# Causal attention, layer norms and a top-two routed expert feed-forward layer

A Trainium2 kernel in raw Bass, and a series of changes to it. Each change is traced through the code, then its result is given.

The kernel normalizes the input chunk by chunk, projects it to queries, keys and values, and stores three-part bfloat16 splits of queries and keys to `qk_d`. Sixteen groups of four heads then run through units of scores, maxima, exponentials and value products, spread over the tensor, vector, scalar and pool engines, with the first 40 units overlapped with the projection. Two further layer norms and a router follow; `store_x2` writes the normalized tokens from `yx` to `x2_d`, and tokens are ranked per expert with matmuls into `bk(3)` and placed into expert tiles with matmuls into `bk(7)`. A later loop over 71 expert tiles gathers tokens, copies that expert's weights into `w1`, and runs two products with a Gelu between them. Every cross-engine order is a hand-written semaphore count, and PSUM banks and SBUF bytes are reused between phases under those counts.

## The inputs

The reference program's inputs, by name, type and shape:

~~~text
L0_attn_content: float32 [4, 1024, 256]
L0_attn_Wq: float32 [256, 256]
L0_attn_Wk: float32 [256, 256]
L0_attn_Wv: float32 [256, 256]
L0_ffn_router_w: float32 [256, 8]
L0_ffn_w_fc: float32 [8, 256, 1024]
L0_ffn_w_proj: float32 [8, 1024, 256]
~~~

## The kernel

This version passes the check below. Parts that the changes do not touch are left out, as marked.

~~~python
import concourse.bass as bass
from concourse import mybir
from contextlib import ExitStack
def sandwich(nc, x_d, wq_d, wk_d, wv_d, router_d, wfc_d, wproj_d, out_d):
    F32, BF16, I32, U32 = mybir.dt.float32, mybir.dt.bfloat16, mybir.dt.int32, mybir.dt.uint32
    ACT = mybir.ActivationFunctionType
    ALU = mybir.AluOpType
    AX = mybir.AxisListType
    ds = bass.ds
    P = 128
    NB, N, D = x_d.shape
    H, DH = 16, D // 16
    KC = D // P
    QT = N // P
    NH = NB * H
    TT = NB * QT
    E, _, FF = wfc_d.shape
    FC = FF // P
    TOPK = 2
    NT = TT * TOPK + E - 1
    NTOK = NB * N
    CT = 512
    TPC = CT // P
    CPB = N // CT
    TERMS = 6
    SROWS = TERMS * DH
    Q_SCALE = DH ** -0.5
    EPS = 1e-5
    WSTEP = KC * FF
    assert WSTEP == FC * D and CPB == 2 and N == 1024
    qk_d = nc.dram_tensor("qk_parts", [2, 3, NB * D, N], BF16, kind="Internal").ap()
    DG = D + 2
    x2_d = nc.dram_tensor("expert_in", [NTOK + P, DG], F32, kind="Internal").ap()
    ys_d = nc.dram_tensor("expert_out", [NTOK + P, D], F32, kind="Internal").ap()
# ... lines 35 to 39 left out
    with ctx:
        def sb(name, shape, dt=F32):
            return ctx.enter_context(nc.sbuf_tensor(name, shape, dt))
        def sem(name):
            return ctx.enter_context(nc.semaphore(name))
# ... lines 45 to 48 left out
        KB = 256
        GH = 4
        NSL = 3
        VW = DH + 1
        GQK = GH * 2 * KB
# ... lines 54 to 59 left out
        NPR = TOPK * TT
        PCE, HSL = 8, 3
# ... lines 62 to 68 left out
        NET = 3
# ... lines 70 to 119 left out
        TE = TPC * E
# ... lines 121 to 164 left out
        def piece(n):
            nonlocal o
            o += n
            return ym[:, o - n:o]
# ... lines 169 to 176 left out
        ps = ctx.enter_context(nc.psum_tensor("ps", [P, 8, 512], F32))
        def bk(i):
            return ps[:, i, :]
# ... lines 180 to 277 left out
        U = GH * QT
        NGR = NH // GH
        MROW = 96
        MR = 3 * QT
        assert SROWS == MROW and N == 1024 and NGR == 16 and QT == 8
        HQ = QT // 2
        HALVES = (1, 0)
        BURSTS = tuple((i, 1) for i in range(QT)) + tuple((i, 0) for i in range(HQ))
        NBU = len(BURSTS)
        NCH = (NBU + HQ) * GH
        LAG_M, LAG_E, LAG_B = 9, 10, 9
        NPC = 1
        def diagonal(b):
            i, hf = BURSTS[b]
            return hf == i // 4
        def upper(b):
            i, hf = BURSTS[b]
            return min(max((i + 1) * P - hf * 512, 0), 512)
        NDG = sum(diagonal(b) for b in range(NBU))
        BURST_IN_8 = (4, 7, 9)
        at_chunk = [U + LAG_B + U * c // NCH for c in range(NCH)]
        def chunk_of(b, hl):
            n = GH * b + hl
            return 4 * (n // 3) + n % 3
        def is_corner(c):
            return c % 4 == 3
# ... lines 304 to 310 left out
        def segments(b, piece):
            up = upper(b)
            out = [("n", 0, up)] if up else []
            if up < 512:
                out.append(("v", up, 512))
            if diagonal(b):
                out.append(("d", up - P, up))
            return out
# ... lines 319 to 321 left out
        AT_VH = U - 2
        def due(at, k):
            return [(n, x // U) for n, x in enumerate(at) if x % U == k]
        assert U * 2 == NCH
        LAST_RING = (4, 5, 1, 2)
        def ebank(c, g):
            if isinstance(g, int) and g == NGR - 1:
                return LAST_RING[c % 4]
            return 4 + c % 2
        def live(p, back):
            return not isinstance(p, int) or 0 <= p - back < NGR
        begins = [min(b for b in range(NBU) if BURSTS[b][1] == hf) for hf in HALVES]
        pv0 = [at_piece[NPC * b] for b in begins]
        M_HALF = (0, 1, 1, 1)
        M_BEFORE_PV = (GH + 1, 2 * GH)
        M_AFTER_NORM = (2, 2, 2, 3)
# ... lines 338 to 341 left out
        G = TT // TPC
        ORDER = (0, 1, 2, 3, 4, 5, 7, 6)
        FIRST_LN, NPAIR = 6, NGR - 6
        FOURS = (5, 7, 6)
        IN_TAIL = 6
        def x2_done(g):
            return 2 * (g + 1) if 2 * g + 1 < NPAIR else NPAIR + 1 + FOURS.index(g)
        def ln_live(p):
            return not isinstance(p, int) or FIRST_LN <= p < NGR
        STEADY = {7: ("bn_y", 0), 8: ("bn_y", 1), 9: ("var_y", 0), 13: ("add", 0), 17: ("add", 1),
                  18: ("bn_x", 0), 19: ("bn_x", 1), 20: ("var_x", 0), 24: ("scale", 0), 26: ("scale", 1)}
        ROOT_Y, ROOT_X = 10, 21
# ... lines 354 to 364 left out
        at_place = [x + 11 for x in at_first]
        assert FIRST_LN == 2 * NSL and 2 * NPAIR == FOURS[0] * TPC and max(at_place) < at_norm[1]
        def tail(at, p, k):
            if not isinstance(p, int) or p < NGR:
                return []
            return [n for n, x in enumerate(at) if x == U * (p - NGR) + k]
        def x_bank(i, kc):
            return 0 if i < IN_TAIL or kc == 0 else 4
        LG0 = (TT + 1) * E
        def lg_at(i):
            return (3, LG0 + TE * i) if i < G - 1 else (5, 0)
        assert LG0 + TE * (G - 1) <= 512
        CRT, CRP = 5, 2
        NCONST = 22
        NZERO = 7
        def wait_pos(eng, s, v):
            if isinstance(v, int) and v <= 0:
                return
            eng.wait_ge(s, v)
        NC = NB * CPB
        UNIT0, PER = 3, 8
        PRO = PER * (NC - UNIT0)
        assert U < PRO <= U + LAG_B
        def early(c, pos):
            n = PER * (c - UNIT0) + pos
            return [divmod(n, U)] if n >= 0 else []
# ... lines 391 to 399 left out
        Q_TERMS, K_TERMS = (0, 1, 2, 0, 1, 0), (0, 0, 0, 1, 1, 2)
        def load_side(eng, g, u, ty):
            dst, terms = ((qs[u], Q_TERMS), (ks[u], K_TERMS))[ty]
            for r, part in enumerate(terms):
                eng.dma_start(dst[r * DH:(r + 1) * DH, :, :],
                              qk_d[ty, part, ds(g * (GH * DH), GH * DH), :].rearrange("(h d) n -> d h n", d=DH))\
                   .then_inc(s_ld[u], 16)
        def turn_bank(hl, g):
            return 7 if isinstance(g, int) and g == 0 else 6 + HALVES[M_HALF[hl]]
        @block.sync
        def _(sp):
            for s in range(CPB):
                sp.dma_start(xc[s], x_t[:, s * TPC:(s + 1) * TPC, :]).then_inc(s_x[s], 16)
            for w, src in enumerate((wq_d, wk_d, wv_d)):
                sp.dma_start(wqkv[:, w], src.rearrange("(k p) d -> p k d", p=P)).then_inc(s_w, 16)
            def store_parts(c, g):
                b, cc = divmod(c, CPB)
                sp.wait_ge(s_p3, 4 * c + g + 1)
                ty, cg = divmod(g, KC)
                sp.dma_start(qk_d[ty, :, b * D + cg * P:b * D + (cg + 1) * P, cc * CT:(cc + 1) * CT]
                             .rearrange("s r t -> r s t"), parts[(4 * c + g) % 8]).then_inc(s_st[(4 * c + g) % 8], 16)
            def load_chunk(c):
                sp.wait_ge(s_xt, KC * (c - 1))
                sp.dma_start(xc[c % 2], x_t[:, c * TPC:(c + 1) * TPC, :]).then_inc(s_x[c % 2], 16)
            def load_group(g, u):
                for ty in range(2):
                    load_side(sp, g, u, ty)
            assert NGR // NB >= NSL
            load_chunk(2)
            for c in range(NC):
                for g in range(4):
                    if g == 2 and c + 3 < NC:
                        load_chunk(c + 3)
                    store_parts(c, g)
                if c == CPB - 1:
                    for n in (0, 1, 4, 5):
                        sp.wait_ge(s_st[n], 16)
                    load_side(sp, 0, 0, 0)
                elif c in (3, 5):
                    load_group((c - 1) // 2, (c - 1) // 2)
            for n in range(8):
                sp.wait_ge(s_st[n], 16 * NC // 2)
            sp.wait_ge(s_ve, 2 * NB * CPB)
            sp.dma_start(x1[:, :, :], x_t).then_inc(s_xin, 16)
            sp.wait_ge(s_zero, NZERO)
            sp.dma_start(router[:, :, 0:E], router_d.rearrange("(k p) e -> p k e", p=P)).then_inc(s_rw, 16)
            for c in range(3):
                n = (TT + 1) // 3
                sp.dma_start(ys_t[:, n * c:n * (c + 1), :], zero.unsqueeze(1).to_broadcast([P, n, D])).then_inc(s_ysz, 16)
            sp.dma_start(x2_d[NTOK:NTOK + P, 0:D], zero).then_inc(s_ysz, 16)
            sp.dma_start(x2_d[NTOK:NTOK + P, D:DG], zero[:, 0:2]).then_inc(s_ysz, 16)
            wfc_v = wfc_d.rearrange("e (k p) f -> p (e k) f", p=P)
            wfc_s = wfc[:, :].rearrange("p (c f) -> p c f", f=FF)
            def load_wfc(c):
                sp.dma_start(wfc_s[:, c:c + 1, :], wfc_v[:, c:c + 1, :]).then_inc(s_wfc, 16)
            with sp.Fori(0, (NGR - 1 - NSL) // NSL) as r:
                for u in range(NSL):
# ... lines 457 to 460 left out
            def load_wproj(e):
                sp.dma_start(arena[:, e * WSTEP:(e + 1) * WSTEP].rearrange("p (c d) -> p c d", c=FC),
                             wproj_d[e].rearrange("(c p) d -> p c d", p=P)).then_inc(s_wp, 16)
            assert (NGR - 3) % NSL == 1 and (NGR - 2) % NSL == 2 and (NGR - 1) % NSL == 0 and a0 == 4 * WSTEP
            def store_x2(i):
                g = ORDER[i]
                sp.wait_ge(s_x2, x2_done(g))
                sp.dma_start(x2_t[:, g * TPC:(g + 1) * TPC, 0:D], yx[:, g * TPC:(g + 1) * TPC, :]).then_inc(s_x2w[i], 16)
            def store_gate(i):
                g = ORDER[i]
                sp.wait_ge(s_gt, i + 1)
                sp.dma_start(x2_t[:, g * TPC:(g + 1) * TPC, D:DG], gate[:, g * TPC:(g + 1) * TPC, :]).then_inc(s_gw, 16)
# ... lines 473 to 497 left out
            for g in range(TT // TPC):
                sp.wait_ge(s_add, x2_done(g))
                sp.dma_start(out_t[:, g * TPC:(g + 1) * TPC, :], x1[:, g * TPC:(g + 1) * TPC, :]).then_inc(s_x1o, 16)
            for s in range(2):
# ... lines 502 to 506 left out
        def _(pool):
# ... lines 508 to 513 left out
            pool.memset(tle[:, :, :], float(P)).then_inc(s_const, 1)
            pool.memset(ones[:, :], 1.0).then_inc(s_const, 1)
            pool.memset(causal[:, :], 1.0).then_inc(s_const, 1)
            pool.memset(identb[:, :], 0.0).then_inc(s_const, 1)
            pool.memset(dmask[:, :], 0.0).then_inc(s_const, 1)
            pool.memset(zero8[:, :], 0.0).then_inc(s_const, 1)
# ... lines 520 to 526 left out
            pool.iota(iota_l[:, :], [[1, P]], base=0, channel_multiplier=0,
                      allow_small_or_imprecise_dtypes=True).then_inc(s_zero, 1)
            pool.iota(pcol[:, :], [[0, 1]], base=0, channel_multiplier=1,
                      allow_small_or_imprecise_dtypes=True).then_inc(s_zero, 1)
            pool.iota(trash[:, :], [[0, 1]], base=NTOK + P, channel_multiplier=1,
                      allow_small_or_imprecise_dtypes=True).then_inc(s_zero, 1)
            pool.iota(iota_e[:, :], [[1, E]], base=0, channel_multiplier=0,
                      allow_small_or_imprecise_dtypes=True).then_inc(s_const, 1)
            pool.iota(thr[:, :], [[P, TT]], base=0, channel_multiplier=0,
                      allow_small_or_imprecise_dtypes=True).then_inc(s_const, 1)
            pool.iota(iota_c[:, :], [[P, NT]], base=0, channel_multiplier=0,
                      allow_small_or_imprecise_dtypes=True).then_inc(s_const, 1)
            pool.wait_ge(s_const, NCONST - 6)
            pool.affine_select(out=lower[:, :], in_=lower[:, :], compare_op=ALU.is_gt, fill=0.0,
# ... lines 541 to 553 left out
            def split(n):
                pool.wait_ge(s_p2, n + 1)
                pool.tensor_tensor(parts[n % 8][:, 2, :], resid[n % 2], parts[n % 8][:, 1, :],
                                   ALU.subtract).then_inc(s_p3, 1)
            pool.wait_ge(s_const, NCONST)
            def root_y(m, n):
                pool.wait_ge(s_vary, m + 1)
                pool.tensor_tensor(rstd[:, 0, 0:n], mv[:, 0, 0:n, 1], mhalf[:, 0:n], ALU.pow).then_inc(s_rsy, 1)
                pool.wait_ge(s_rsy, m + 1)
            def root_x(m, n):
                pool.wait_ge(s_varx, m + 1)
                pool.tensor_tensor(rstd[:, 1, 0:n], mv[:, 1, 0:n, 1], mhalf[:, 0:n], ALU.pow).then_inc(s_rsx, 1)
                pool.wait_ge(s_rsx, m + 1)
            pool.wait_ge(s_zero, NZERO)
            def body(p, u, units=range(U)):
                for k in units:
# ... lines 570 to 595 left out
                    if k == AT_VH and live(p, 0):
                        if isinstance(p, int) and p <= 1:
                            pool.wait_ge(s_ve, 2 * CPB if p == 0 else 2 * NC)
                        wait_pos(pool, s_pv, NBU * (p - 2))
                        pool.tensor_copy(vh[u][:, :, :, 0:DH].rearrange("p h i d -> p (h i) d"),
# ... lines 601 to 619 left out
                    for n in tail(at_root_x, p, k):
                        root_x(NPAIR + n, TPC)
            for c in range(NC):
                for pos in range(PER):
                    if pos == 0 and c:
                        split(4 * c - 1)
                    if pos in (3, 5):
# ... lines 627 to 629 left out
                    if pos == 7:
                        split(4 * c + 2)
            split(4 * NC - 1)
            groups(pool, body)
            root_y(NPAIR + 2, TPC)
            root_x(NPAIR + 2, TPC)
            def gather(t):
                if t >= 2:
                    pool.wait_ge(s_me, t - 1)
                pool.indirect_dma_start(out=xslot[t % 2], out_offset=None, in_=x2_d,
                                        in_offset=bass.IndirectOffsetOnAxis(ap=tok[:, t:t + 1], axis=0))\
                    .then_inc(s_xs[t % 2], 16)
# ... lines 642 to 649 left out
            for i in range(G):
                pool.wait_ge(s_x2w[i], 16)
            pool.wait_ge(s_gw, 16 * G)
            pool.wait_ge(s_ysz, 16 * 5)
# ... lines 654 to 666 left out
        def _(act):
            act.wait_ge(s_zero, 1)
            nc.scalar.activation(warm[:, 0:1], cst0[:, 0:1], ACT.Sqrt).then_inc(s_warm, 1)
            def root_c(n, s):
                act.wait_ge(s_var, n + 1)
                nc.scalar.activation(std[:, s, :], mv[:, s, :, 1], ACT.Sqrt).then_inc(s_std, 1)
            def apply_c(n, s):
                act.wait_ge(s_bias, n + 1)
                for t in range(TPC):
                    ins = nc.scalar.activation(xc[s][:, t, :], xc[s][:, t, :], ACT.Identity,
                                               scale=rstd[:, s, t:t + 1], bias=negm[:, s, t:t + 1])
                ins.then_inc(s_xn, 1)
            def copy_xn(n, s, kc):
                act.wait_ge(s_xt, KC * n + kc + 1)
                wait_pos(act, s_qk, 4 * (n - 1))
                nc.scalar.copy(xnT[s][:, kc, :], bk(6 + kc)).then_inc(s_xtc, 1)
            def part0(n):
                g = n % 4
                act.wait_ge(s_qk, n + 1)
                wait_pos(act, s_st[n % 8], 16 * (n // 8))
                nc.scalar.mul(parts[n % 8][:, 0, :], bk(4 + g % 2), Q_SCALE if g < KC else 1.0).then_inc(s_p1, 1)
            def part1(n):
                act.wait_ge(s_res, n + 1)
                nc.scalar.copy(parts[n % 8][:, 1, :], resid[n % 2]).then_inc(s_p2, 1)
            def values(c, j):
                act.wait_ge(s_v, 2 * c + j + 1)
                for t in range(2):
                    i = TPC * (c % CPB) + 2 * j + t
                    dst = v_sb.rearrange("p (b h i d) -> p b h i d", b=NB, h=H, i=QT)[:, c // CPB, :, i, :]
                    ins = nc.scalar.copy(dst, bk(6 + j)[:, t * D:(t + 1) * D].rearrange("p (h d) -> p h d", h=H))
                ins.then_inc(s_ve, 1)
            def exp_gate(i):
                g = ORDER[i]
                act.wait_ge(s_d2, i + 1)
                nc.scalar.activation(gtmp[:, g * TPC:(g + 1) * TPC], gtmp[:, g * TPC:(g + 1) * TPC],
                                     ACT.Exp).then_inc(s_ex2, 1)
            def copy_x2(i, kc):
                act.wait_ge(s_x2t, KC * i + kc + 1)
                nc.scalar.copy(x2T[:, kc, :], bk(x_bank(i, kc))).then_inc(s_x2e, 1)
            def copy_l(i):
                if i == 0:
                    act.wait_ge(s_ysz, 16 * 5)
                act.wait_ge(s_lt, i + 1)
                nc.scalar.copy(lgT[:, :], bk(0)[:, 0:P]).then_inc(s_lc, 1)
# ... lines 711 to 745 left out
            root_c(1, 1)
            for c in range(NC):
                for pos in range(PER):
                    if pos == 0:
# ... lines 750 to 765 left out
                    elif pos == 5:
                        if c + 1 < NC:
                            copy_xn(c + 1, (c + 1) % 2, 1)
                        if c == CPB:
                            for n in (2, 3, 6, 7):
                                act.wait_ge(s_st[n], 16)
                            load_side(act, 0, 0, 1)
                    elif pos == 6:
# ... lines 774 to 796 left out
            def mix(t, s):
                for hf in range(2):
                    act.wait_ge(s_fc, 2 * t + hf + 1)
                    wait_pos(act, s_pr, t - 1)
                    nc.scalar.activation(hidT[s][:, 4 * hf:4 * hf + 4, :],
                                         bk(1 + hf).rearrange("p (c t) -> p c t", c=4), ACT.Gelu).then_inc(s_ge, 1)
# ... lines 803 to 812 left out
            def root_y(q):
                act.wait_ge(s_var3, q + 1)
                nc.scalar.activation(std[:, q % 2, :], mv[:, q % 2, :, 1], ACT.Sqrt).then_inc(s_std3, 1)
            def apply_y(q):
                act.wait_ge(s_nm, q + 1)
                for t in range(TPC):
                    ins = nc.scalar.activation(yv[:, q * TPC + t, :], yv[:, q * TPC + t, :], ACT.Identity,
                                               scale=rstd[:, q % 2, t:t + 1], bias=negm[:, q % 2, t:t + 1])
                ins.then_inc(s_ap, 1)
# ... lines 822 to 826 left out
        def _(pe):
# ... lines 828 to 858 left out
            def chunk(p, u, c, back):
# ... lines 860 to 866 left out
                if is_corner(c):
                    hl, i = divmod(c // 4, HQ)
                    nc.tensor.matmul(bk(ebank(c, g)), qs[v][0:MROW + MR, hl, i * P:(i + 1) * P],
                                     ks[v][0:MROW + MR, hl, 512:1024], start=True, stop=True).then_inc(s_ST, 1)
                    return
                b, hl = divmod(3 * (c // 4) + c % 4, GH)
# ... lines 873 to 875 left out
                nc.tensor.matmul(bk(ebank(c, g)), ks[v][0:MROW + MR, hl, i * P:(i + 1) * P],
                                 qs[v][0:MROW + MR, hl, hf * 512:(hf + 1) * 512],
                                 start=True, stop=True).then_inc(s_ST, 1)
            def pieces(p, u, k):
                for n, back in due(at_piece, k):
# ... lines 881 to 884 left out
                    et, out = et_sb[b % NET], bk(6 + hf)
                    if isinstance(g, int) and g == 0 and n == 0:
                        pe.wait_ge(s_poz, 1)
                    if b == 0 and piece == 0:
                        pe.wait_ge(s_vc, g + 1)
                    if i == 0 and piece == 0:
                        j = HALVES.index(hf)
                        wait_pos(pe, s_norm, 2 * (g - 1) + (j + 1))
                        pe.wait_ge(s_mtc, min(GH * g + M_BEFORE_PV[j], NH) if isinstance(g, int) else
                                   GH * g + M_BEFORE_PV[j])
                    if piece == 0:
                        pe.wait_ge(s_expB, NCH * g + (chunk_of(b, GH - 1) + 1))
                    for n, (kind, q0, q1) in enumerate(segments(b, piece)):
                        if kind == "d":
                            pe.wait_ge(s_mask, NDG * g + sum(diagonal(x) for x in range(b + 1)))
                        for hl in range(GH):
                            rows, lhs, rhs = {
                                "v": (VW, vh[v][:, hl, i, :], et[:, hl, q0:q1]),
                                "n": (VW, vone[:, :], et[:, hl, q0:q1]),
                                "d": (DH, vh[v][:, hl, i, 0:DH], md_sb[b % NET][:, hl, :])}[kind]
                            ins = nc.tensor.matmul(out[32 * hl:32 * hl + rows, q0:q1], lhs, rhs,
                                                   start=(i == 0 and piece == 0 and n == 0), stop=False, skip_group_check=True)
                    if piece == NPC - 1:
                        ins.then_inc(s_pv, 1)
            def turn_x(i, kc):
                if i == 0 and kc == 0:
                    pe.wait_ge(s_max, QT * NH)
                pe.wait_ge(s_x2, x2_done(ORDER[i]))
                if x_bank(i, kc) == 0:
                    if kc == 0:
                        wait_pos(pe, s_lc, i)
                    wait_pos(pe, s_x2e, KC * i + kc if i <= IN_TAIL else KC * (i - 1) + 1)
                else:
                    pe.wait_ge(s_expB, NCH * NGR)
                    if i > IN_TAIL:
                        pe.wait_ge(s_x2e, KC * i)
                for t in range(TPC):
                    ins = nc.tensor.transpose(bk(x_bank(i, kc))[:, t * P:(t + 1) * P],
                                              yx[:, ORDER[i] * TPC + t, kc * P:(kc + 1) * P], ident[:, :])
                ins.then_inc(s_x2t, 1)
            def logits(i):
                if i == 0:
                    pe.wait_ge(s_rw, 16)
                pe.wait_ge(s_x2e, KC * (i + 1))
                for kc in range(KC):
                    for t in range(TPC):
                        ins = nc.tensor.matmul(bk(0)[32 * t:32 * t + 32, 0:P], router[:, kc, :], x2T[:, kc, t * P:(t + 1) * P],
                                               start=(kc == 0), stop=(kc == KC - 1), skip_group_check=True)
                ins.then_inc(s_lt, 1)
            def turn_back(i):
                bank, c0 = lg_at(i)
                pe.wait_ge(s_bz, 1)
                if i:
                    pe.wait_ge(s_rp, CRP * (i - 1) + 1)
                pe.wait_ge(s_lc, i + 1)
                nc.tensor.matmul(bk(bank)[:, c0:c0 + TE], lgT[:, :],
                                 ident[:, :].rearrange("p (t w) -> p t w", w=32)[:, :, 0:E],
                                 start=(bank != 3), stop=True, skip_group_check=True).then_inc(s_lg, 1)
            rank = bk(3)[:, 0:(TT + 1) * E].rearrange("p (t e) -> p t e", e=E)
            def count(g):
                pe.wait_ge(s_oh, g + 1)
                wait_pos(pe, s_rp, CRP * (g - 1) + 1 if g else 0)
                nc.tensor.matmul(rank[:, g * TPC:(g + 1) * TPC, :], lower[:, :], oh_bf[:, g * TPC:(g + 1) * TPC, :],
                                 start=False, stop=False, skip_group_check=True)
                for t in range(g * TPC, (g + 1) * TPC):
                    ins = nc.tensor.matmul(rank[:, t + 1:TT + 1, :], ones[:, :],
                                           oh_bf[:, t, :].unsqueeze(1).to_broadcast([P, TT - t, E]),
                                           start=False, stop=(t == TT - 1), skip_group_check=True)
                ins.then_inc(s_rank, 1)
            def body(p, u, units=range(U)):
                for k in units:
                    for g in tail(at_count, p, k):
                        count(g)
                    for n in tail(at_turn_x, p, k):
# ... lines 959 to 963 left out
                    for j, back in due(at_turn, k):
# ... lines 965 to 968 left out
                        for t in range(HQ):
                            ins = nc.tensor.transpose(bk(6 + hf)[:, t * P:(t + 1) * P],
                                                      po_sb[:, (HQ * hf + t) * P:(HQ * hf + t + 1) * P], ident[:, :])
                        ins.then_inc(s_T4, 1)
                    pieces(p, u, k)
                    todo = due(at_chunk, k)
                    chunk(p, u, *todo[0])
                    if live(p, 0):
                        hl, i = divmod(k, QT)
                        if k == 0:
                            pe.wait_ge(s_ld[u], 16 * 2 * TERMS * ((p - u) // NSL + 1) if isinstance(p, int) else
                                       (16 * 2 * TERMS // NSL) * (p + (NSL - u)))
                        wait_pos(pe, s_max, U * p + k - 1)
                        for hf in range(2):
                            ins = nc.tensor.matmul(bk(2 * (k % 2) + hf), qs[u][0:SROWS, hl, i * P:(i + 1) * P],
                                                   ks[u][0:SROWS, hl, hf * 512:(hf + 1) * 512], start=True, stop=True)
                        ins.then_inc(s_S, 1)
                    for hl, back in due(at_m, k):
                        if not live(p, back):
                            continue
                        h = GH * (p - back) + hl
                        if isinstance(p, int) and h == GH:
                            pe.wait_ge(s_poz, 1)
                        pe.wait_ge(s_sp, 4 * h + 4)
                        turned[0] += 1
                        past = p - M_AFTER_NORM[hl]
                        wait_pos(pe, s_norm, 2 * past + (M_HALF[hl] + 1) if not isinstance(p, int) or past >= 0 else 0)
                        nc.tensor.matmul(bk(turn_bank(hl, p - back))[MROW:MROW + MR, 0:P],
                                         mparts[:, hl % 2].rearrange("p s i -> p (s i)"), identb[:, :],
                                         start=True, stop=True).then_inc(s_mtp, 1)
                    for c, back in todo[1:]:
                        chunk(p, u, c, back)
            for kc in range(KC):
                turn(0, 0, kc)
            pe.wait_ge(s_const, NCONST)
            for c in range(NC):
                for pos in range(PER):
                    if pos in (0, 2):
                        keys(4 * c + pos // 2)
                    elif pos in (1, 3):
                        values(c, pos // 2)
                    elif pos in (6, 7):
                        keys(4 * c + pos - 4)
                    elif c + 1 < NC:
                        turn(c + 1, (c + 1) % 2, pos - 4)
                    for p, k in early(c, pos):
                        body(p, p % NSL, (k,))
            pe.wait_ge(s_res, 4 * NC)
            pe.wait_ge(s_ones, NSL)
            groups(pe, body)
            pe.wait_ge(s_expB, NCH * NGR)
            pe.wait_ge(s_norm, 2 * NGR)
            for i in range(IN_TAIL, G):
                for kc in range(KC):
                    turn_x(i, kc)
                logits(i)
                turn_back(i)
                count(i)
            for q in range(NPR // PCE):
                if q == 0:
                    pe.wait_ge(s_lo1, G)
                pe.wait_ge(s_hip, q + 1)
                for n in range(PCE):
                    j, tt = divmod(q * PCE + n, TT)
                    ins = nc.tensor.matmul(bk(7)[:, 0:2 * NT], lo1[:, ORDER.index(tt // TPC), j, tt % TPC, :],
                                           hi1[q % HSL][:, n, :, :].rearrange("p v c -> p (v c)"),
                                           start=(q == 0 and n == 0), stop=(q * PCE + n == NPR - 1),
                                           skip_group_check=True)
                ins.then_inc(s_inv, 1)
            pe.wait_ge(s_tab, 1)
            def transpose_x(t, s):
                pe.wait_ge(s_xs[s], 16 * (t // 2 + 1) if isinstance(t, int) else t * 8 + 8 * (2 - s))
                wait_pos(pe, s_me, t)
                for kc in range(KC):
                    ins = nc.tensor.transpose(bk(0)[:, kc * P:(kc + 1) * P], xslot[s][:, kc * P:(kc + 1) * P],
                                              ident[:, :])
                ins.then_inc(s_mt, 1)
            def first_product(t, s):
                pe.wait_ge(s_w1, t + 1)
                pe.wait_ge(s_me, t + 1)
                for hf in range(2):
                    wait_pos(pe, s_ge, 2 * t + hf - 1)
                    for c in range(4):
                        for kc in range(KC):
                            ins = nc.tensor.matmul(bk(1 + hf)[:, c * P:(c + 1) * P],
                                                   w1[s][:, kc * FF + (4 * hf + c) * P:kc * FF + (4 * hf + c + 1) * P], xsT[:, kc, :],
                                                   start=(kc == 0), stop=(kc == KC - 1), skip_group_check=True)
                    ins.then_inc(s_fc, 1)
            def second_product(t, s, off):
                if isinstance(t, int) and t == 0:
                    pe.wait_ge(s_wp, 16 * E)
                wait_pos(pe, s_yo, t - 1)
                for c in range(FC):
                    if c % 4 == 0:
                        pe.wait_ge(s_ge, 2 * t + c // 4 + 1)
                    ins = nc.tensor.matmul(bk(5 + s)[:, 0:D], hidT[s][:, c, :], arena[:, ds(off + c * D, D)],
                                           start=(c == 0), stop=(c == FC - 1))
                ins.then_inc(s_pr, 1)
            def expert(t):
                return pe.value_load(tab[0:1, ds(t, 1)], min_val=0, max_val=(E - 1) * WSTEP)
            def step(t, s, first=False, last=False):
                if not last:
                    first_product(t, s)
                    if not (isinstance(t, int) and t == NT - 1):
                        transpose_x(t + 1, 1 - s)
                if not first:
                    second_product(t - 1, 1 - s, expert(t - 1))
            transpose_x(0, 0)
            step(0, 0, first=True)
            step(1, 1)
            step(2, 0)
# ... lines 1080 to 1083 left out
            for t in range(2 * NL2 + 3, NT):
                step(t, t % 2)
            step(NT, NT % 2, last=True)
        @block.vector
        def _(dve):
# ... lines 1089 to 1097 left out
            CH = 2 * TPC + 1
            def stats_c(n, s, have):
                dve.wait_ge(s_x[s], have)
                ln_stats([xc[s][:, t, :] for t in range(TPC)], s, TPC, s_bn, CH * n, s_var)
            def bias_c(n, s):
                dve.wait_ge(s_std, n + 1)
                nc.vector.reciprocal(rstd[:, s, :], std[:, s, :]).then_inc(s_bn, 1)
                dve.wait_ge(s_bn, CH * (n + 1))
                nc.vector.scalar_tensor_tensor(out=negm[:, s, :], in0=mv[:, s, :, 0], scalar=-1.0, in1=rstd[:, s, :],
                                               op0=ALU.mult, op1=ALU.mult).then_inc(s_bias, 1)
            def rest(n):
                g = n % 4
                dve.wait_ge(s_p1, n + 1)
                wait_pos(dve, s_p3, n - 1)
                nc.vector.scalar_tensor_tensor(out=resid[g % 2], in0=bk(4 + g % 2),
                                               scalar=Q_SCALE if g < KC else 1.0, in1=parts[n % 8][:, 0, :],
                                               op0=ALU.mult, op1=ALU.subtract).then_inc(s_res, 1)
# ... lines 1115 to 1142 left out
            def place(i):
# ... lines 1144 to 1159 left out
                if i == 0:
                    dve.wait_ge(s_zero, NZERO)
                dve.wait_ge(s_x2w[i // 2], 16)
                dve.wait_ge(s_lo, 3 * i + 3)
                for j in range(TOPK):
# ... lines 1165 to 1177 left out
            def tile(buf, t):
                return buf[:, ds(t, 1), :]
            def bn_y(t, j):
                nc.vector.bn_stats(stats[:, 0, j, :], tile(yx, t)).then_inc(s_bny, 1)
            def bn_x(t, j):
                nc.vector.bn_stats(stats[:, 1, j, :], tile(x1, t)).then_inc(s_bnx, 1)
            def var_y(c0, n):
                dve.wait_ge(s_bny, c0 + n)
                nc.vector.memset(pause[:, :], 0.0)
                for j in range(n):
                    nc.vector.bn_aggr(mv[:, 0, j, :], stats[:, 0, j, :]).then_inc(s_bny, 1)
                dve.wait_ge(s_bny, c0 + 2 * n)
                nc.vector.tensor_scalar(mv[:, 0, 0:n, 1], mv[:, 0, 0:n, 1], EPS, None, ALU.add).then_inc(s_vary, 1)
            def var_x(c0, n):
                dve.wait_ge(s_bnx, c0 + n)
                nc.vector.memset(pause[:, :], 0.0)
                for j in range(n):
                    nc.vector.bn_aggr(mv[:, 1, j, :], stats[:, 1, j, :]).then_inc(s_bnx, 1)
                dve.wait_ge(s_bnx, c0 + 2 * n)
                nc.vector.tensor_scalar(mv[:, 1, 0:n, 1], mv[:, 1, 0:n, 1], EPS, None, ALU.add).then_inc(s_varx, 1)
            def add(t, j):
                return nc.vector.scalar_tensor_tensor(out=tile(x1, t), in0=tile(yx, t), scalar=rstd[:, 0, j:j + 1],
                                                      in1=tile(x1, t), op0=ALU.mult, op1=ALU.add)
            def keep_shift(t, n):
                nc.vector.tensor_tensor(shift[:, ds(t, n)], mv[:, 0, 0:n, 0], rstd[:, 0, 0:n], ALU.mult).then_inc(s_shift, 1)
            def scale(t, j):
                return nc.vector.tensor_scalar(tile(yx, t), tile(x1, t), mv[:, 1, j, 0:1], rstd[:, 1, j:j + 1],
                                               ALU.subtract, ALU.mult)
            def steady(p, k):
# ... lines 1207 to 1216 left out
                elif step == "add":
# ... lines 1218 to 1221 left out
                    else:
                        add(t0 + 1, 1).then_inc(s_add, 1)
                        keep_shift(t0, 2)
                elif step == "bn_x":
                    if j == 0:
                        dve.wait_ge(s_add, m + 1)
                        nc.vector.memset(pause[:, :], 0.0)
                    bn_x(t0 + j, j)
# ... lines 1230 to 1236 left out
            def four_bn_y(n):
                dve.wait_ge(s_norm, 2 * (NGR - GH) if n == 0 else 2 * NGR - 1 if n == 1 else 2 * NGR)
                for j in range(TPC):
                    bn_y(TPC * FOURS[n] + j, j)
            def four_add(n):
                dve.wait_ge(s_rsy, NPAIR + n + 1)
                for j in range(TPC):
                    ins = add(TPC * FOURS[n] + j, j)
                ins.then_inc(s_add, 1)
                keep_shift(TPC * FOURS[n], TPC)
            def four_bn_x(n):
                dve.wait_ge(s_add, NPAIR + n + 1)
                for j in range(TPC):
                    bn_x(TPC * FOURS[n] + j, j)
            def four_scale(n):
                dve.wait_ge(s_rsx, NPAIR + n + 1)
                for j in range(TPC):
                    ins = scale(TPC * FOURS[n] + j, j)
                ins.then_inc(s_x2, 1)
            def four_c0(n):
                return 4 * NPAIR + 2 * TPC * n
            def body(p, u, units=range(U)):
                for k in units:
# ... lines 1260 to 1278 left out
                    if live(p, 0):
# ... lines 1280 to 1283 left out
                        nc.vector.tensor_reduce(negmax[:, hl % 2, i:i + 1], ps[:, 2 * (k % 2):2 * (k % 2) + 2, :],
                                                AX.XY, ALU.max, negate=True).then_inc(s_max, 1)
                    if ln_live(p) and k in STEADY:
                        steady(p, k)
# ... lines 1288 to 1337 left out
            rest(4 * NC - 1)
            dve.wait_ge(s_ve, 2 * NC)
            dve.wait_ge(s_mtc, GH)
            nc.vector.memset(ps[:, 6:8, :], 0.0).then_inc(s_poz, 1)
            groups(dve, body)
            four_bn_y(2)
# ... lines 1344 to 1352 left out
            def link(ins):
                n_r[0] += 1
                ins.then_inc(s_r, 1)
                dve.wait_ge(s_r, n_r[0])
            dve.wait_ge(s_rank, G)
            link(nc.vector.tensor_copy(cnt[:, :], rank[:, TT, :]))
# ... lines 1359 to 1367 left out
            for j in range(TOPK):
                ins = nc.vector.tensor_tensor(tmp[:, j], oh[:, j], base[:, :].unsqueeze(1).to_broadcast([P, TT, E]),
                                              ALU.mult)
            nc.vector.tensor_tensor(posf[:, :, :], posf[:, :, :], lof[:, :, :], ALU.subtract)
# ... lines 1372 to 1377 left out
            def hot(q):
                if q == 0:
                    for i in (4, 5):
                        dve.wait_ge(s_x2w[i], 16)
                wait_pos(dve, s_inv, q - HSL + 1)
                nc.vector.tensor_tensor(hi1[q % HSL][:, :, 1, :],
                                        colf_n[:, q * PCE:(q + 1) * PCE].unsqueeze(2).to_broadcast([P, PCE, NT]),
                                        iota_c[:, :].unsqueeze(1).to_broadcast([P, PCE, NT]),
                                        ALU.is_equal).then_inc(s_hi, 1)
            for q in range(NPR // PCE):
# ... lines 1388 to 1399 left out
            nc.vector.tensor_tensor(tok[:, :], df, dpad, ALU.add).then_inc(s_tok, 1)
            link(nc.vector.tensor_tensor(tmp_n[:, :, :], endt[0:1, :].unsqueeze(1).to_broadcast([1, NT, E]),
                                         iota_c[0:1, :].unsqueeze(2).to_broadcast([1, NT, E]), ALU.is_le))
            link(nc.vector.tensor_reduce(tabf[:, :], tmp_n[:, :, :], AX.X, ALU.add))
            link(nc.vector.tensor_scalar(tabf[:, :], tabf[:, :], float(E - 1), float(WSTEP), ALU.min, ALU.mult))
            nc.vector.tensor_copy(tab[:, :], tabf[:, :]).then_inc(s_tab, 1)
            def copy_w(t, s):
                wait_pos(dve, s_fc, 2 * t - 2)
                off = dve.value_load(tab[0:1, ds(t, 1)], min_val=0, max_val=(E - 1) * WSTEP)
                nc.vector.tensor_copy(w1[s], wfc[:, ds(off, WSTEP)]).then_inc(s_w1, 1)
            def copy_x(t, s):
                dve.wait_ge(s_mt, t + 1)
                nc.vector.scalar_tensor_tensor(out=gsel[:, ds(t, 1)], in0=xslot[s][:, D + 1:D + 2],
                                               scalar=jsel[:, ds(t, 1)], in1=xslot[s][:, D:D + 1],
                                               op0=ALU.mult, op1=ALU.add).then_inc(s_gs, 1)
                wait_pos(dve, s_fc, 2 * t)
                nc.vector.tensor_copy(xsT[:, :, :], bk(0)[:, 0:KC * P].rearrange("p (k t) -> p k t", k=KC))\
                  .then_inc(s_me, 1)
            def copy_y(t, s):
                dve.wait_ge(s_pr, t + 1)
                if not isinstance(t, int) or t >= 2:
                    dve.wait_ge(s_ys[s], 16 * (t // 2) if isinstance(t, int) else 8 * t - 8 * s)
                dve.wait_ge(s_gs, t + 1)
                nc.vector.tensor_scalar(yslot[s], bk(5 + s)[:, 0:D], gsel[:, ds(t, 1)], None, ALU.mult).then_inc(s_yo, 1)
            def mix(t, s):
                if not isinstance(t, int) or t < NT - 1:
                    if not isinstance(t, int) or t:
                        copy_w(t + 1, 1 - s)
                    copy_x(t + 1, 1 - s)
                if not isinstance(t, int) or t >= 1:
                    copy_y(t - 1, 1 - s)
            dve.wait_ge(s_tab, 1)
            dve.wait_ge(s_wfc, 16 * E * KC)
            copy_w(0, 0)
            for i in (6, 7):
                dve.wait_ge(s_x2w[i], 16)
            copy_w(1, 1)
            copy_x(0, 0)
            mix(0, 0)
            mix(1, 1)
            mix(2, 0)
            NL3 = (NT - 4) // 2
            with dve.Fori(0, NL3) as q:
                mix(2 * q + 3, 1)
                mix(2 * q + 4, 0)
            for t in range(2 * NL3 + 3, NT + 1):
                mix(t, t % 2)
            NQ, CF = TT // TPC, 2 * TPC
            def spread(q):
                dve.wait_ge(s_yl[q], 16)
                for t in range(TPC):
# ... lines 1451 to 1473 left out
_INS = ['L0_attn_content', 'L0_attn_Wq', 'L0_attn_Wk', 'L0_attn_Wv', 'L0_ffn_router_w', 'L0_ffn_w_fc', 'L0_ffn_w_proj']
def kernel(**inputs):
# ... lines 1476 to 1481 left out
    for name in _INS:
        a = _np.ascontiguousarray(inputs[name])
        arrays[f"in_{name}"] = a
        args.append(nc.dram_tensor(f"in_{name}", a.shape, _mybir.dt.from_np(a.dtype), kind="ExternalInput").ap())
    shape = inputs[_INS[0]].shape
    args.append(nc.dram_tensor("out_0", shape, _mybir.dt.float32, kind="ExternalOutput").ap())
# ... lines 1488 to 1491 left out
~~~

## The check

Each version is built for the chip and then run in the instruction-level simulator with its race detector on. The run must end, and the outputs must be finite and agree with the reference within bounds. A version can fail by a data race (a PSUM bank conflict among them), a semaphore race, a deadlock, NaN or inf, wrong values, a read of memory that it has not written, or a refusal by the build. The simulator fills memory that was never written with NaN and refuses most reads of bytes that still belong to an earlier tile.

## Change 1, to the kernel above

~~~diff
--- before.py
+++ after.py
@@ -940,6 +940,9 @@
                 nc.tensor.matmul(bk(bank)[:, c0:c0 + TE], lgT[:, :],
                                  ident[:, :].rearrange("p (t w) -> p t w", w=32)[:, :, 0:E],
                                  start=(bank != 3), stop=True, skip_group_check=True).then_inc(s_lg, 1)
+            def keep_clock(n):
+                for _ in range(n):
+                    nc.tensor.matmul(bk(1), ones[:, :], identb[:, :].unsqueeze(1).to_broadcast([P, 4, P]), start=True, stop=True)
             rank = bk(3)[:, 0:(TT + 1) * E].rearrange("p (t e) -> p t e", e=E)
             def count(g):
                 pe.wait_ge(s_oh, g + 1)
@@ -1019,11 +1022,16 @@
             pe.wait_ge(s_expB, NCH * NGR)
             pe.wait_ge(s_norm, 2 * NGR)
             for i in range(IN_TAIL, G):
+                if i == G - 1:
+                    pe.wait_ge(s_add, x2_done(ORDER[i]))
+                    keep_clock(12)
                 for kc in range(KC):
                     turn_x(i, kc)
                 logits(i)
                 turn_back(i)
                 count(i)
+            pe.wait_ge(s_r, 3)
+            keep_clock(10)
             for q in range(NPR // PCE):
                 if q == 0:
                     pe.wait_ge(s_lo1, G)
@@ -1035,6 +1043,7 @@
                                            start=(q == 0 and n == 0), stop=(q * PCE + n == NPR - 1),
                                            skip_group_check=True)
                 ins.then_inc(s_inv, 1)
+            keep_clock(24)
             pe.wait_ge(s_tab, 1)
             def transpose_x(t, s):
                 pe.wait_ge(s_xs[s], 16 * (t // 2 + 1) if isinstance(t, int) else t * 8 + 8 * (2 - s))
@@ -1431,8 +1440,6 @@
             dve.wait_ge(s_tab, 1)
             dve.wait_ge(s_wfc, 16 * E * KC)
             copy_w(0, 0)
-            for i in (6, 7):
-                dve.wait_ge(s_x2w[i], 16)
             copy_w(1, 1)
             copy_x(0, 0)
             mix(0, 0)
~~~

The change adds `keep_clock` matmuls into `bk(1)` at three points of the tensor queue and drops the vector engine's waits on `s_x2w[6]` and `s_x2w[7]` before `copy_w(1, 1)`. Two things are to be checked: whether every other engine's access to `bk(1)` is ordered against the added matmuls, and whether the last two `store_x2` reads of `yx` finish before anything overwrites those bytes.

`keep_clock` writes `bk(1)` from the tensor queue. The vector engine read that bank in its `negmax` reductions, and `turn_x(0, 0)` has waited for `s_max` at `QT * NH` = 512, all of them. The last group's scores use bank 1 of `LAST_RING`, covered by `s_expB` at `NCH * NGR` = 1024. The next writer, `first_product`, is on the same queue. The bursts are ordered.

`store_x2(6)` and `store_x2(7)` read `yx` tiles 28–31 and 24–27. The vector engine never touches `x2_d`, so its `s_x2w` waits serve to free bytes of `yx`: `place` waits on `s_x2w[i // 2]`, `hot` on 4 and 5, the removed loop on 6 and 7 before `w1[1]` is written.

`copy_w(1, 1)` now stands behind `s_tab`, its own engine's count, and `s_wfc`, a count of other DMAs; its `s_fc` wait is for 0. Those loads are all issued ahead of `store_x2(6)` and `store_x2(7)`, so they vouch for neither store. `copy_x(0, 0)`, ordered through the pool's gather, comes afterwards. The copy overwrites `yx` under an unfinished read: a data race.

Verdict: it fails with a data race.

Result: the version failed with a data race.

~~~text
RaceCondition: Single-core race (core 0)
WRITE(yx) without proper synchronization with prior op READ(yx) that updates s_x2w6 to 16, but this WRITE only waited on s_x2w6 >= 0. The prior op is SDMA packets on HWDGE queue of SP (qSPDynamicHW) engines 0,1,2,3,4,5,6,7,8,9,10,11,12,13,14,15 (#264 on engine 0).
Prior Instruction I-377 :  SP DMACopy wait:S[s_x2]>=12 out=[dt.float32@expert_in_set+924672:[[258, 128], [33024, 4], [1, 256]]] in=[dt.float32@yx_set+7168:[[8192, 128], [256, 4], [1, 256]]] queue=qSPDynamicHW mode=Copy oob_is_err=True cce_op=AluOpType.bypass single_packet=False ant_dge_precooked=True  update:S[s_x2w6]+=16
Current Instruction I-13602 : DVE TensorCopy out=[dt.float32@yx_set+5380:[[8192, 128], [1, 2048]]] in=[dt.float32@wfc_set:R[DVE_tmp_13605][[16384, 128], [1, 2048]]]  update:S[s_w1]++1
~~~

## Change 2, to the kernel above

~~~diff
--- before.py
+++ after.py
@@ -940,6 +940,9 @@
                 nc.tensor.matmul(bk(bank)[:, c0:c0 + TE], lgT[:, :],
                                  ident[:, :].rearrange("p (t w) -> p t w", w=32)[:, :, 0:E],
                                  start=(bank != 3), stop=True, skip_group_check=True).then_inc(s_lg, 1)
+            def keep_clock(n):
+                for _ in range(n):
+                    nc.tensor.matmul(bk(1), ones[:, :], identb[:, :].unsqueeze(1).to_broadcast([P, 4, P]), start=True, stop=True)
             rank = bk(3)[:, 0:(TT + 1) * E].rearrange("p (t e) -> p t e", e=E)
             def count(g):
                 pe.wait_ge(s_oh, g + 1)
@@ -987,8 +990,6 @@
                         if not live(p, back):
                             continue
                         h = GH * (p - back) + hl
-                        if isinstance(p, int) and h == GH:
-                            pe.wait_ge(s_poz, 1)
                         pe.wait_ge(s_sp, 4 * h + 4)
                         turned[0] += 1
                         past = p - M_AFTER_NORM[hl]
@@ -1019,11 +1020,16 @@
             pe.wait_ge(s_expB, NCH * NGR)
             pe.wait_ge(s_norm, 2 * NGR)
             for i in range(IN_TAIL, G):
+                if i == G - 1:
+                    pe.wait_ge(s_add, x2_done(ORDER[i]))
+                    keep_clock(12)
                 for kc in range(KC):
                     turn_x(i, kc)
                 logits(i)
                 turn_back(i)
                 count(i)
+            pe.wait_ge(s_r, 3)
+            keep_clock(10)
             for q in range(NPR // PCE):
                 if q == 0:
                     pe.wait_ge(s_lo1, G)
@@ -1035,6 +1041,7 @@
                                            start=(q == 0 and n == 0), stop=(q * PCE + n == NPR - 1),
                                            skip_group_check=True)
                 ins.then_inc(s_inv, 1)
+            keep_clock(24)
             pe.wait_ge(s_tab, 1)
             def transpose_x(t, s):
                 pe.wait_ge(s_xs[s], 16 * (t // 2 + 1) if isinstance(t, int) else t * 8 + 8 * (2 - s))
@@ -1431,8 +1438,6 @@
             dve.wait_ge(s_tab, 1)
             dve.wait_ge(s_wfc, 16 * E * KC)
             copy_w(0, 0)
-            for i in (6, 7):
-                dve.wait_ge(s_x2w[i], 16)
             copy_w(1, 1)
             copy_x(0, 0)
             mix(0, 0)
~~~

The change adds three `keep_clock` bursts, removes the tensor queue's `s_poz` wait at `h == GH`, and removes the `s_x2w[6]` and `s_x2w[7]` waits before `copy_w(1, 1)`. Two things are to be checked: whether the `h == GH` matmul stays ordered after the memset of `ps[:, 6:8, :]`, and whether the stores counted on `s_x2w[6]` and `s_x2w[7]` have read `yx` before its bytes are rewritten.

Head `h` = 4 is `hl` 0 of group 1, so `turn_bank` gives `6 + HALVES[0]`, bank 7, and the matmul writes rows from `MROW` = 96 there. The memset of `ps[:, 6:8, :]` covers the same bank and quadrant; it starts once `s_mtc` reaches 4 and signals `s_poz`.

With `LAG_M` 9 this turn falls in unit `p` 1, `k` 9. `past` is 1 - 2, so the `s_norm` wait vanishes. `s_sp` at 20 stands for the `mparts` made from head 4's maxima, reduced in units 32 to 39, inside the `PRO` = 40 units ahead of the memset. The unit's score matmul waits for `s_max` at 40, also ahead of it. The remaining `s_poz` wait guards the first piece of group 0, which needs chunk 4, issued in unit 43. Nothing orders the matmul after the memset, and the Trainium skill's PSUM page makes two engines on one bank and quadrant a collision.

`copy_w(1, 1)` also loses its wait for stores 6 and 7 reading `yx`, but it stands in the expert phase, so bank 7 is met first.

Verdict: it fails with a data race.

Result: the version failed with a data race.

~~~text
PsumBankConflict: PSUM bank conflict (core 0): PE WRITE(ps) and the earlier DVE WRITE(ps) both use PSUM bank 7, partitions 96-127, and nothing orders them: the earlier instruction is DVE instruction #172 and engine PE is only synchronized with DVE instructions through #171. Two engines may not access one 2048-byte PSUM bank within the same 32-partition quadrant at the same time, reads included and whether or not their bytes overlap (here partitions 0-127 on DVE and 96-119 on PE): the bank is one single-ported RAM per partition and the hardware does not arbitrate. On trn2 the NEFF runs to completion and NRT reports TRAINIUM_NC_ERROR_TYPE_PSUM_COLLISION (NRT_EXEC_COMPLETED_WITH_ERR, code 1004), a colliding read can return corrupted data and a colliding Activation or DVE write is mostly dropped; measured for every pairing of a PE write, an Activation read or write and a DVE read or write in one block, clean across quadrants and across banks. Order the two with a semaphore wait, or put them on different banks. (neuron-cc's scheduler fences such pairs, in a pass concourse does not run; Tile serializes the accesses to each PSUM bank.)
[cut]
~~~

## Change 3, to the kernel above

This one passes the check and is taken as given; some later changes start from it.

~~~diff
--- before.py
+++ after.py
@@ -940,6 +940,9 @@
                 nc.tensor.matmul(bk(bank)[:, c0:c0 + TE], lgT[:, :],
                                  ident[:, :].rearrange("p (t w) -> p t w", w=32)[:, :, 0:E],
                                  start=(bank != 3), stop=True, skip_group_check=True).then_inc(s_lg, 1)
+            def keep_clock(n):
+                for _ in range(n):
+                    nc.tensor.matmul(bk(1), ones[:, :], identb[:, :].unsqueeze(1).to_broadcast([P, 4, P]), start=True, stop=True)
             rank = bk(3)[:, 0:(TT + 1) * E].rearrange("p (t e) -> p t e", e=E)
             def count(g):
                 pe.wait_ge(s_oh, g + 1)
~~~

## Change 4, on top of change 3

~~~diff
--- before.py
+++ after.py
@@ -683,7 +683,7 @@
             def part0(n):
                 g = n % 4
                 act.wait_ge(s_qk, n + 1)
-                wait_pos(act, s_st[n % 8], 16 * (n // 8))
+                wait_pos(act, s_st[g], 16 * (n // 4 - 1))
                 nc.scalar.mul(parts[n % 8][:, 0, :], bk(4 + g % 2), Q_SCALE if g < KC else 1.0).then_inc(s_p1, 1)
             def part1(n):
                 act.wait_ge(s_res, n + 1)
@@ -1022,11 +1022,16 @@
             pe.wait_ge(s_expB, NCH * NGR)
             pe.wait_ge(s_norm, 2 * NGR)
             for i in range(IN_TAIL, G):
+                if i == G - 1:
+                    pe.wait_ge(s_add, x2_done(ORDER[i]))
+                    keep_clock(12)
                 for kc in range(KC):
                     turn_x(i, kc)
                 logits(i)
                 turn_back(i)
                 count(i)
+            pe.wait_ge(s_r, 3)
+            keep_clock(10)
             for q in range(NPR // PCE):
                 if q == 0:
                     pe.wait_ge(s_lo1, G)
@@ -1038,6 +1043,7 @@
                                            start=(q == 0 and n == 0), stop=(q * PCE + n == NPR - 1),
                                            skip_group_check=True)
                 ins.then_inc(s_inv, 1)
+            keep_clock(24)
             pe.wait_ge(s_tab, 1)
             def transpose_x(t, s):
                 pe.wait_ge(s_xs[s], 16 * (t // 2 + 1) if isinstance(t, int) else t * 8 + 8 * (2 - s))
~~~

The change makes `part0` wait on `s_st[g]` for `16 * (n // 4 - 1)` in place of `s_st[n % 8]`, and calls `keep_clock` at three points of the tensor queue. Two things are to be checked: whether the increments from `store_parts` issued before `part0(n)` can bring `s_st[g]` to that count, and whether the added writes to `bk(1)` are ordered against its other users.

`store_parts` adds 16 to `s_st[(4 * c + g) % 8]`, so `s_st[0]` grows only at even `c`. `part0(n)` now asks `s_st[g]` for `16 * (n // 4 - 1)`. Indices 0 to 7 ask for nothing. `part0(8)` asks for 16, given by the store of `c` 0; `part0(12)` asks for 32, given by `c` 0 and 2. `part0(16)` asks for 48, while the stores of earlier chunks give 32.

The third increment of `s_st[0]` is the store of `c` 4, `g` 0. That store waits for `s_p3` at 17, which is `split(16)`; it waits for `s_p2` at 17, which is `part1(16)`; that waits for `s_res` at 17, from `rest(16)`, which waits for `s_p1` at 17, and that is `part0(16)` itself. The scalar queue is strict FIFO, so everything behind this wait stands too, and the other engines run dry.

The bursts into `bk(1)` come behind `s_expB` at 1024 and `s_max` at 512, which cover that bank's earlier readers, but the tensor queue never gets there. The circle closes in the projection phase: a deadlock.

Verdict: it deadlocks.

Result: the version deadlocked.

~~~text
DeadlockException: Deadlock detected!
simulate(): machine quiescent with 50 timeline(s) still parked — deadlock:
  core 0 I-108: parked on SemWait { wait: SyncWait { sync_type: semaphore, id: 117, ant_name: Some("s_p3"), wait_mode: sem_ge_imm, wait_value: Some(16), wait_reg: None }, receive_overhead_ns: 0 }
  core 0 I-11478: parked on SemWait { wait: SyncWait { sync_type: semaphore, id: 114, ant_name: Some("s_p1"), wait_mode: sem_ge_imm, wait_value: Some(17), wait_reg: None }, receive_overhead_ns: 11 }
  core 0 I-2643: parked on SemWait { wait: SyncWait { sync_type: semaphore, id: 118, ant_name: Some("s_st0"), wait_mode: sem_ge_imm, wait_value: Some(48), wait_reg: None }, receive_overhead_ns: 8 }
[cut]
~~~

## Change 5, to the kernel above

~~~diff
--- before.py
+++ after.py
@@ -683,7 +683,7 @@
             def part0(n):
                 g = n % 4
                 act.wait_ge(s_qk, n + 1)
-                wait_pos(act, s_st[n % 8], 16 * (n // 8))
+                wait_pos(act, s_st[g], 16 * (n // 4 - 1))
                 nc.scalar.mul(parts[n % 8][:, 0, :], bk(4 + g % 2), Q_SCALE if g < KC else 1.0).then_inc(s_p1, 1)
             def part1(n):
                 act.wait_ge(s_res, n + 1)
~~~

The change makes `part0` wait on `s_st[g]` for `16 * (n // 4 - 1)` where it waited on `s_st[n % 8]` for `16 * (n // 8)`. Two things are to be checked: whether the store that last read `parts[n % 8]` has finished whenever the new wait passes, and whether `s_st[g]` can reach each awaited count without a store that itself depends on `part0(n)`.

`parts[n % 8]` is last read by the store of index `n - 8`. For `n` 8 to 11 the new wait is 16 on `s_st[g]`, which is that store's own semaphore. For `n` 12 to 15 it is 32 on `s_st[g]`, completed by the store of `c` 2. Stores 4 and 5 are finished by then, since the sync queue waits for `(0, 1, 4, 5)` before issuing `c` 2. For stores 6 and 7 the scalar queue itself waits on `(2, 3, 6, 7)` at `c == CPB`. Whenever the new wait passes, the slot is free.

`store_parts` adds to `s_st[(4 * c + g) % 8]`, so `s_st[0]` receives 16 at `c` 0, 2, 4 and 6. `part0(16)` asks for `16 * (4 - 1)` = 48, and the chunks before it supply 32.

The missing 16 belong to the store of `c` 4, `g` 0, which needs `s_p3` 17 from `split(16)`, hence `s_p2` 17 from `part1(16)`, hence `s_res` 17 from `rest(16)`, hence `s_p1` 17 from `part0(16)`. The wait depends on its own instruction: the kernel deadlocks.

Verdict: it deadlocks.

Result: the version deadlocked.

~~~text
DeadlockException: Deadlock detected!
simulate(): machine quiescent with 50 timeline(s) still parked — deadlock:
  core 0 I-108: parked on SemWait { wait: SyncWait { sync_type: semaphore, id: 117, ant_name: Some("s_p3"), wait_mode: sem_ge_imm, wait_value: Some(16), wait_reg: None }, receive_overhead_ns: 0 }
  core 0 I-11430: parked on SemWait { wait: SyncWait { sync_type: semaphore, id: 114, ant_name: Some("s_p1"), wait_mode: sem_ge_imm, wait_value: Some(17), wait_reg: None }, receive_overhead_ns: 11 }
  core 0 I-2643: parked on SemWait { wait: SyncWait { sync_type: semaphore, id: 118, ant_name: Some("s_st0"), wait_mode: sem_ge_imm, wait_value: Some(48), wait_reg: None }, receive_overhead_ns: 8 }
[cut]
~~~

## Change 6, on top of change 3

This one passes the check and is taken as given; some later changes start from it.

~~~diff
--- before.py
+++ after.py
@@ -1022,11 +1022,16 @@
             pe.wait_ge(s_expB, NCH * NGR)
             pe.wait_ge(s_norm, 2 * NGR)
             for i in range(IN_TAIL, G):
+                if i == G - 1:
+                    pe.wait_ge(s_add, x2_done(ORDER[i]))
+                    keep_clock(12)
                 for kc in range(KC):
                     turn_x(i, kc)
                 logits(i)
                 turn_back(i)
                 count(i)
+            pe.wait_ge(s_r, 3)
+            keep_clock(10)
             for q in range(NPR // PCE):
                 if q == 0:
                     pe.wait_ge(s_lo1, G)
@@ -1038,6 +1043,7 @@
                                            start=(q == 0 and n == 0), stop=(q * PCE + n == NPR - 1),
                                            skip_group_check=True)
                 ins.then_inc(s_inv, 1)
+            keep_clock(24)
             pe.wait_ge(s_tab, 1)
             def transpose_x(t, s):
                 pe.wait_ge(s_xs[s], 16 * (t // 2 + 1) if isinstance(t, int) else t * 8 + 8 * (2 - s))
~~~

## Change 7, on top of change 6

~~~diff
--- before.py
+++ after.py
@@ -417,7 +417,7 @@
                 sp.wait_ge(s_p3, 4 * c + g + 1)
                 ty, cg = divmod(g, KC)
                 sp.dma_start(qk_d[ty, :, b * D + cg * P:b * D + (cg + 1) * P, cc * CT:(cc + 1) * CT]
-                             .rearrange("s r t -> r s t"), parts[(4 * c + g) % 8]).then_inc(s_st[(4 * c + g) % 8], 16)
+                             .rearrange("s r t -> r s t"), parts[(4 * c + g) % 8]).then_inc(s_st[g], 16)
             def load_chunk(c):
                 sp.wait_ge(s_xt, KC * (c - 1))
                 sp.dma_start(xc[c % 2], x_t[:, c * TPC:(c + 1) * TPC, :]).then_inc(s_x[c % 2], 16)
~~~

The change makes `store_parts` add its completion to `s_st[g]`, with `g` from 0 to 3, in place of `s_st[(4 * c + g) % 8]`. Two things are to be checked: whether every wait on `s_st[4]` to `s_st[7]` still has increments that satisfy it, and whether each count awaited on `s_st[0]` to `s_st[3]` identifies the store whose completion the waiter needs.

`store_parts` now adds only to `s_st[0]` to `s_st[3]`, and no other line adds to `s_st[4]` to `s_st[7]`. Yet the sync queue waits for `s_st[4]` and `s_st[5]` at 16 after the stores of `c` 1, and the scalar queue for `s_st[6]` and `s_st[7]` at `c == CPB`. Those waits never pass. Such a stall becomes a deadlock only when every queue has parked, and the scalar queue's tuple `(2, 3, 6, 7)` reaches `s_st[2]` before `s_st[6]`.

`s_st[2]` now receives 16 from the store of `c` 0, `g` 2 and 16 from that of `c` 1, `g` 2. They are issued behind `s_p3` at 3 and at 7, with no wait between them for the first to land, and both stand ahead of the sync queue's stalled wait. The Trainium skill's DMA page explains that each engine adds its own 1, so increments of two DMAs in flight mix in one count. The scalar queue's wait for 16 therefore passes on either store or on a mixture, although `load_side(act, 0, 0, 1)` reads the columns of both. The count identifies neither store: a semaphore race, met before every queue has parked.

Verdict: it fails with a semaphore race.

Result: the version failed with a semaphore race.

~~~text
SemaphoreRace: Activation (I-2584) waits for semaphore $120 s_st2 >= 16, which can be met by SP (I-66) (incremented it to 16) and also by SP (I-76) (incremented it to 32): on hardware the wait may pass after either.
~~~

## Change 8, to the kernel above

~~~diff
--- before.py
+++ after.py
@@ -437,8 +437,8 @@
                     load_side(sp, 0, 0, 0)
                 elif c in (3, 5):
                     load_group((c - 1) // 2, (c - 1) // 2)
-            for n in range(8):
-                sp.wait_ge(s_st[n], 16 * NC // 2)
+            for g in range(4):
+                sp.wait_ge(s_st[g], 16 * NB * CPB)
             sp.wait_ge(s_ve, 2 * NB * CPB)
             sp.dma_start(x1[:, :, :], x_t).then_inc(s_xin, 16)
             sp.wait_ge(s_zero, NZERO)
~~~

The change replaces the sync queue's wait for `16 * NC // 2` on all eight `s_st` semaphores by a wait for `16 * NB * CPB` on the first four. Two things are to be checked: whether stores counted on `s_st[4]` to `s_st[7]` have landed before later loads read `qk_d`, and whether `store_parts` brings `s_st[0]` to `s_st[3]` to the awaited count.

`store_parts` spreads its 32 stores by `(4 * c + g) % 8`: even chunks add to `s_st[0]` to `s_st[3]`, odd chunks to `s_st[4]` to `s_st[7]`. `load_side` reads all 1024 columns of `qk_d`, and odd chunks hold the upper 512. The new loop names no semaphore of an odd chunk, and no awaited store comes behind those of chunk 7, so it does not cover chunk 7's stores for the loads behind it. That hole matters only if the loop is passed.

The even chunks are 0, 2, 4 and 6, so each of the first four semaphores ends at 4 * 16 = 64. The wait asks for `16 * NB * CPB` = 16 * 4 * 2 = 128. Every store precedes it on the sync queue and no other line adds to `s_st`, so the queue stops at `s_st[0]`.

Only groups 0, 1 and 2 were loaded ahead of it, which leaves `s_ld[0]` at 12 * 16 = 192. Group 3 uses slot 0 again, and the tensor queue waits there for 384. The loads of later groups stand behind the stopped wait. The tensor queue parks, scores cease, and the vector and scalar engines wait for them forever: a deadlock.

Verdict: it deadlocks.

Result: the version deadlocked.

~~~text
DeadlockException: Deadlock detected!
simulate(): machine quiescent with 8 timeline(s) still parked — deadlock:
  The program has branches, so an instruction said to be still to come may never run.
  Core 0: SP is stuck at I-170 (EventSemaphore, just before kernel.py:443): s_st0 (Sem118) is 64 and must be >= 128. Everything found on this core that adds to it has run; SP I-152 (DMACopy, kernel.py:419) is the last in program order.
  Core 0: DVE is stuck at I-11710 (EventSemaphore, just before kernel.py:1284): s_S (Sem132) is 96 and must be >= 97. PE I-6419 (Matmult, kernel.py:983) would add 1, but comes 2 instructions after I-6417, where PE is stuck; 223 more instructions would add to it.
[cut]
~~~

## Change 9, on top of change 6

~~~diff
--- before.py
+++ after.py
@@ -1022,9 +1022,6 @@
             pe.wait_ge(s_expB, NCH * NGR)
             pe.wait_ge(s_norm, 2 * NGR)
             for i in range(IN_TAIL, G):
-                if i == G - 1:
-                    pe.wait_ge(s_add, x2_done(ORDER[i]))
-                    keep_clock(12)
                 for kc in range(KC):
                     turn_x(i, kc)
                 logits(i)
~~~

The change removes the wait on `s_add` and the `keep_clock(12)` burst that preceded the last `turn_x` calls, leaving the other two bursts. Two things are to be checked: whether the waits inside `turn_x` alone order its reads of `yx` after the vector engine's writes, and whether the remaining writes to `bk(1)` follow every earlier access to that bank by other engines.

For `i` = 7, `turn_x` reads `yx` tiles `ORDER[7] * TPC + t`, 24 to 27. The last writer is `four_scale(2)`, on tiles `TPC * FOURS[2] + j`, the same four, with `s_x2` incremented on the final one. `x2_done(6)` is 10 + 1 + 2 = 13, the full count of ten pairs and three fours, and `turn_x` waits for `s_x2` at 13. The vector queue is strict FIFO, so this covers all four tiles. The removed `s_add` wait counted `add`, and `four_add(2)` stands ahead of `four_scale(2)` on the vector queue, so it never covered that last write of `yx`.

The two remaining bursts write `bk(1)`. The vector engine's reductions of banks 0 to 3 number `U * NGR` = 512, awaited by `s_max` at `QT * NH` in `turn_x(0, 0)`. The last group's scores in bank 1 of `LAST_RING` are covered by `s_expB` at 64 * 16 = 1024, directly in front of the loop. Afterwards `mix` on the scalar engine reads `bk(1)` only behind `s_fc`, raised by `first_product`, which follows the bursts on the tensor queue, where matmuls complete in program order. Both places hold, and a removed wait can park no queue.

Verdict: it passes the check.

Result: the version passed the check.

## Change 10, on top of change 6

~~~diff
--- before.py
+++ after.py
@@ -1030,8 +1030,6 @@
                 logits(i)
                 turn_back(i)
                 count(i)
-            pe.wait_ge(s_r, 3)
-            keep_clock(10)
             for q in range(NPR // PCE):
                 if q == 0:
                     pe.wait_ge(s_lo1, G)
~~~

The change removes the tensor queue's wait on `s_r` and the `keep_clock(10)` burst between the last `count` and the matmuls into `bk(7)`. Two things are to be checked: whether `s_lo1` and `s_hip` alone guarantee that `lo1` and `hi1` are written before those matmuls read them, and whether all earlier accesses to `bk(7)` by other engines have ended by then.

The matmuls read `lo1` in the slices `ORDER.index(tt // TPC)`, one per group, and `s_lo1` at `G` = 8 stands in front of the first of them. `hi1` has `HSL` = 3 slots; batch `q` waits for `s_hip` at `q + 1`, and `hot(q)` waits for `s_inv` at `q - 2` before rewriting a slot. The removed wait stood once in front of all eight batches, while `hot(3)` needs `s_inv` at 1, raised behind it. It counted `link` steps, which start with the copy of `cnt`, so it never stood for the later contents of `hi1`; the waits repeated per batch do.

`bk(7)` was zeroed by the vector memset, whose `s_poz` the first piece of group 0 awaited. It then held value products and their transposes, released by `s_norm`; `2 * NGR` = 32 is awaited ahead of the tail loop. The turned maxima were copied out under `s_mtc`, and the last group's pieces waited for `min(GH * g + M_BEFORE_PV[j], NH)` = 64, all heads. The first matmul has `start` true, so old sums are dropped. Both places hold without the `s_r` wait.

Verdict: it passes the check.

Result: the version passed the check.
